# A change to a kernel

A Trainium2 kernel in raw Bass. Each change is traced through the code before it is run; then its result is given, and at the end why.

## The reference

~~~python
import numpy as np
import jax
import jax.numpy as jnp
def _softmax(x, axis=-1):
    return jax.nn.softmax(x, axis=axis)
def _gelu(x):
    return jax.nn.gelu(x, approximate=True)
def _silu(x):
    return jax.nn.silu(x)
def _sigmoid(x):
    return jax.nn.sigmoid(x)
def _layernorm(x, axis=-1, eps=1e-05):
    m = jnp.mean(x, axis=axis, keepdims=True)
    v = jnp.var(x, axis=axis, keepdims=True)
    return (x - m) / jnp.sqrt(v + eps)
def _scatter_add(tgt, idx, src, axis=0):
    return tgt.at[idx].add(src)
def _segment_sum(src, seg, n):
    return jax.ops.segment_sum(src, seg, n)
kernel_name = 'mk_adj_resnorm_d2_adj_r2_380c8d'
def setup_inputs(seed: int=0):
    np.random.seed(seed)
    _w = jnp.asarray
    def _rec_inputs():
        import jax
        import jax.numpy as jnp
        _gk = jax.random.key(seed)
        x = -0.0004776 + 1.001 * jax.random.normal(jax.random.fold_in(_gk, 1), (2048, 512), jnp.float32)
        _a = jax.random.bernoulli(jax.random.fold_in(_gk, 2), 0.00195312, (2048, 2048))
        _a = jnp.logical_or(_a, jnp.eye(2048, dtype=bool))
        _af = _a.astype(jnp.float32)
        adj = _af
        return (x, adj)
    x, adj = _rec_inputs()
    def _L0_gnn_setup():
        import jax, jax.numpy as jnp
        import numpy as np
        N, H, E, HEADS = (1500, 512, 10000, 8)
        DK = H // HEADS
        key = jax.random.key(seed)
        k1, k2, k3, k4 = jax.random.split(key, 4)
        inst_feature = jax.random.normal(k1, (N, H), dtype=jnp.float32)
        rel_pair_index = jax.random.randint(k2, (E, 2), 0, N, dtype=jnp.int64)
        agg = jnp.zeros((N, N), dtype=jnp.float32)
        agg = agg.at[rel_pair_index[:, 0], rel_pair_index[:, 1]].set(1.0)
        agg = agg.at[jnp.arange(N), jnp.arange(N)].set(1.0)
        std = float(np.sqrt(2.0 / (H + DK)))
        Wq = jax.random.normal(k3, (H, H), dtype=jnp.float32) * std
        Wk = jax.random.normal(k4, (H, H), dtype=jnp.float32) * std
        bq = jnp.zeros((H,), dtype=jnp.float32)
        bk = jnp.zeros((H,), dtype=jnp.float32)
        return {'inst_feature': inst_feature, 'aggregator_matrix': agg, 'rel_pair_index': rel_pair_index, 'Wq': Wq, 'bq': bq, 'Wk': Wk, 'bk': bk}
    _L0_gnn_all = _L0_gnn_setup()
    _L0_gnn_in = {k: v for k, v in _L0_gnn_all.items() if k in ('rel_pair_index', 'Wq', 'bq', 'Wk', 'bk')}
    del _L0_gnn_all
    def _L1_gnn_setup():
        import jax, jax.numpy as jnp
        import numpy as np
        N = 2048
        D_IN = 512
        H = 16
        DH = D_IN // H
        ALPHA = 0.2
        MASK_VAL = -65500.0
        key = jax.random.key(seed)
        ks = jax.random.split(key, 7)
        x = jax.random.normal(ks[0], (N, D_IN), dtype=jnp.float32)
        adj = jax.random.randint(ks[1], (N, N), 0, 2).astype(jnp.float32)
        s = 1.0 / np.sqrt(D_IN)
        W_seq = jax.random.normal(ks[2], (D_IN, D_IN), dtype=jnp.float32) * s
        a1 = jax.random.normal(ks[3], (DH,), dtype=jnp.float32) / np.sqrt(DH)
        a2 = jax.random.normal(ks[4], (DH,), dtype=jnp.float32) / np.sqrt(DH)
        W_out = jax.random.normal(ks[5], (D_IN, D_IN), dtype=jnp.float32) * s
        b_out = jax.random.normal(ks[6], (D_IN,), dtype=jnp.float32) * 0.01
        return {'x': x, 'adj': adj, 'W_seq': W_seq, 'a1': a1, 'a2': a2, 'W_out': W_out, 'b_out': b_out}
    _L1_gnn_all = _L1_gnn_setup()
    _L1_gnn_in = {k: v for k, v in _L1_gnn_all.items() if k in ('W_seq', 'a1', 'a2', 'W_out', 'b_out')}
    del _L1_gnn_all
    return {'x': x, 'adj': adj, 'L0_gnn_rel_pair_index': _L0_gnn_in['rel_pair_index'], 'L0_gnn_Wq': _L0_gnn_in['Wq'], 'L0_gnn_bq': _L0_gnn_in['bq'], 'L0_gnn_Wk': _L0_gnn_in['Wk'], 'L0_gnn_bk': _L0_gnn_in['bk'], 'L1_gnn_W_seq': _L1_gnn_in['W_seq'], 'L1_gnn_a1': _L1_gnn_in['a1'], 'L1_gnn_a2': _L1_gnn_in['a2'], 'L1_gnn_W_out': _L1_gnn_in['W_out'], 'L1_gnn_b_out': _L1_gnn_in['b_out']}
def reference(x, adj, L0_gnn_rel_pair_index, L0_gnn_Wq, L0_gnn_bq, L0_gnn_Wk, L0_gnn_bk, L1_gnn_W_seq, L1_gnn_a1, L1_gnn_a2, L1_gnn_W_out, L1_gnn_b_out):
    import jax
    import jax.numpy as jnp
    def _L0_gnn_ref(inst_feature, aggregator_matrix, rel_pair_index, Wq, bq, Wk, bk):
        import jax, jax.numpy as jnp
        import numpy as np
        N, H, E, HEADS = (1500, 512, 10000, 8)
        DK = H // HEADS
        n = inst_feature.shape[0]
        sub = rel_pair_index[:, 0]
        obj = rel_pair_index[:, 1]
        q = (inst_feature[sub] @ Wq.T + bq).reshape(-1, HEADS, DK)
        k = (inst_feature[obj] @ Wk.T + bk).reshape(-1, HEADS, DK)
        att = ((q * k).sum(-1) / np.sqrt(DK)).T.astype(inst_feature.dtype)
        scores = jnp.zeros((HEADS, n, n), dtype=inst_feature.dtype)
        scores = scores.at[:, sub, obj].set(att)
        mask = (1.0 - aggregator_matrix).astype(bool)
        scores = jnp.where(mask[None], -jnp.inf, scores)
        di = jnp.arange(n)
        scores = scores.at[:, di, di].set(1e-07)
        attn = jax.nn.softmax(scores, axis=2)
        aggregator_factor = attn.sum(axis=0) / HEADS
        return aggregator_factor @ inst_feature
    def _L1_gnn_ref(x, adj, W_seq, a1, a2, W_out, b_out):
        import jax, jax.numpy as jnp
        import numpy as np
        N = 2048
        D_IN = 512
        H = 16
        DH = D_IN // H
        ALPHA = 0.2
        MASK_VAL = -65500.0
        seq = (x @ W_seq).reshape(N, H, DH)
        score1 = jnp.einsum('nhd,d->hn', seq, a1)
        score2 = jnp.einsum('nhd,d->hn', seq, a2)
        scores = score1[:, :, None] + score2[:, None, :]
        scores = jax.nn.leaky_relu(scores, negative_slope=ALPHA)
        scores = scores + (1.0 - adj)[None, :, :] * MASK_VAL
        attn = jax.nn.softmax(scores, axis=-1)
        hidden = jnp.einsum('hij,jhd->ihd', attn, seq).reshape(N, D_IN)
        hidden = hidden @ W_out + b_out
        return jax.nn.elu(hidden)
    x = _layernorm(x + _L0_gnn_ref(x, adj, L0_gnn_rel_pair_index, L0_gnn_Wq, L0_gnn_bq, L0_gnn_Wk, L0_gnn_bk), axis=-1)
    x = _layernorm(x + _L1_gnn_ref(x, adj, L1_gnn_W_seq, L1_gnn_a1, L1_gnn_a2, L1_gnn_W_out, L1_gnn_b_out), axis=-1)
    return x
_drawn_inputs = setup_inputs
def setup_inputs(seed=0):
    import zlib
    import numpy as np
    out = dict(_drawn_inputs(seed))
    spreads = {'L0_gnn_bq': (0.0, 2.0), 'L0_gnn_bk': (0.0, 2.0)}
    factors = {'L0_gnn_Wq': 54.134, 'L0_gnn_Wk': 74.306, 'L1_gnn_b_out': 7.141}
    for name, (base, spread) in spreads.items():
        noise = np.random.default_rng([zlib.crc32(name.encode()), seed]).standard_normal(out[name].shape)
        drawn = base * np.exp(spread * noise) if base else spread * noise
        out[name] = jnp.asarray(drawn.astype(out[name].dtype))
    for name, factor in factors.items():
        out[name] = (out[name] * factor).astype(out[name].dtype)
    return out
~~~

## The kernel

This version passes the check below. Parts that the changes do not touch are left out, as marked.

~~~python
from contextlib import ExitStack
import numpy as np
import concourse.bass as bass
from concourse import mybir
ALU = mybir.AluOpType
ACT = mybir.ActivationFunctionType
X = mybir.AxisListType.X
F32 = mybir.dt.float32
F16 = mybir.dt.float16
BF16 = mybir.dt.bfloat16
I32 = mybir.dt.int32
P = 128
class Stage:
    def __init__(self, sem, steps):
        self.sem, self.n, self.at = sem, len(steps), {s: i for i, s in enumerate(steps)}
    def after(self, turn, step):
        return turn * self.n + (self.at[step] + 1)
def two_layer_graph_attention(nc, x, adj, pairs, Wq, bq, Wk, bk, W_seq, a1, a2, W_out, b_out, out):
    N, D = x.shape
    E = pairs.shape[0]
    NB = N // P
    KT = D // P
    H0, H1 = 8, 16
# ... lines 24 to 30 left out
    KE = 5
# ... lines 32 to 36 left out
    with ExitStack() as ctx:
        def sb(name, shape, dt=F32):
            return ctx.enter_context(nc.sbuf_tensor(name, shape, dt))
        def sem(name):
            return ctx.enter_context(nc.semaphore(name))
# ... lines 42 to 60 left out
        ones = sb("ones", [P, P])
        before = sb("before", [P, P])
# ... lines 63 to 86 left out
        deg = sb("deg", [P, 3, NB])
# ... lines 88 to 109 left out
        ps = ctx.enter_context(nc.psum_tensor("ps", [P, 8, 512], F32))
# ... lines 111 to 192 left out
        fin, stored = sem("fin"), sem("stored")
        NCH = -(-T // CH)
        A_dve = Stage(sem("A_dve"), [f"hot{c}" for c in range(NCH)] + ["shift", "so", "idx", "prod", "red", "att",
                      "src", "attp", "diag", "eqs", "both", "any", "first", "keep", "code", "far", "mask", "back",
                      "gidc", "same", "prior", "one", "lead", "mul", "max", "wide", "put", "mrow", "rec", "gid", "end"])
        A_pe = Stage(sem("A_pe"), [f"list{c}" for c in range(NCH)] + ["turn", "qk", "rows", "lead"])
        A_act = Stage(sem("A_act"), ["xT0", "xT1", "k"])
        B_dve = Stage(sem("B_dve"), ["cur", "idx", "hot", "mx", "d", "cap", "S", "one", "rec",
                                     "add", "end"])
        B_pe = Stage(sem("B_pe"), ["sum"])
        B_act = Stage(sem("B_act"), ["exp"])
        C_dve = Stage(sem("C_dve"), ["cur", "curS", "idx", "hot", "sp", "g", "nb", "w", "wx"]
                      + [f"add{b}" for b in range(NB)] + ["end"])
        C_pe = Stage(sem("C_pe"), [f"corr{b}" for b in range(NB)])
        A_pool = Stage(sem("A_pool"), ["first"])
        O1_pool = Stage(sem("O1_pool"), ["first"])
        O2_pool = Stage(sem("O2_pool"), ["first"])
        O1_dve = Stage(sem("O1_dve"), ["cur", "cidx", "end"])
        O2_dve = Stage(sem("O2_dve"), ["cur", "cidx", "blank", "keep", "rec", "end"])
        owner_zero, owner_clear = sem("owner_zero"), sem("owner_clear")
        B_pool = Stage(sem("B_pool"), ["first"])
        C_pool = Stage(sem("C_pool"), ["first"])
        L_dve = Stage(sem("L_dve"), ["seqh", "Fh"] + [f"{k}{j}" for j in range(NB) for k in ("t1_", "t2_", "p_")]
                      + ["rd", "hid", "end"])
        L_pe = Stage(sem("L_pe"), [f"j{j}" for j in range(NB)])
        c_eb = sem("c_eb")
        k_link = sem("k_link")
        cnt_made, cnt_summed, bad_made, bad_summed, flag_made = (
            sem(n) for n in ("cnt_made", "cnt_summed", "bad_made", "bad_summed", "flag_made"))
        span_made, keys_spread, keys_saved, edges_made = (
            sem(n) for n in ("span_made", "keys_spread", "keys_saved", "edges_made"))
        tab_store, e_arg, e_exp, e_mul, e_agg, e_rec, e_hid = (
            sem(n) for n in ("tab_store", "e_arg", "e_exp", "e_mul", "e_agg", "e_rec", "e_hid"))
        e_gather = [sem(f"e_gather{k}") for k in range(GR)]
# ... lines 227 to 233 stand in the diff
            with eng.Fori(0, T) as u:
                with eng.If(u * P < count):
                    body(u)
        def misfits(eng):
            eng.wait_ge(flag_made, 1)
            return eng.value_load(badi[0:1, 0:1], min_val=0, max_val=4 * P)
        def how_many(eng):
            eng.wait_ge(nv_made, 1)
            return eng.value_load(nvali[0:1, 0:1], min_val=0, max_val=T * P)
        def bank(n, width=512):
            return ps[:, n, 0:width]
        RB = ps[:, 5:8, :].rearrange("p a b -> p (a b)")[:, 0:10 * P].rearrange("p (r e) -> p r e", r=10)
        R0 = ps[:, 6:8, :].rearrange("p a (r e) -> p (a r) e", e=P)
        NW = 2 * KT
        def x_again(b):
            return x_soon[:, b, :] if b < 4 else x_late[:, b, :]
        def turn_banks(b):
            k = 2 * (b % 2)
            return ps[:, k:k + 2, :].rearrange("p a c -> p (a c)").bitcast(F16).rearrange("p (j i) -> p j i", j=NB)
        seq = part(arenaA, 0, [NB, D])
        hid = seq
        x1 = ax
        Wseq = part(stage, 0, [KT, D])
        xT = part(stage, 2304, [2, KT, P])
        eT = part(arenaB, 0, [2, N])
        p_raw = part(arenaB, 0, [N])
        p_buf = part(arenaB, N, [2, N])
        seqh = part(arenaB, 3 * N, [NB, D1 + 1])
        eB = part(stage, 0, [2, N])
        ekb = sb("ekb", [P, NB, KW], F16)
        erow = sb("erow", [P, NB * KE])
        eidx = sb("eidx", [P, NB * KE], I32)
        eend = sb("eend", [P, 2, NB])
        bad = sb("bad", [P, 4])
# ... lines 268 to 280 left out
        sden = sb("sden", [P, 2, H1])
        s12 = part(scores, 0, [NB, 2, H1])
        gm = sb("gm", [P, 3, H1])
# ... lines 284 to 299 left out
        sa = part(arenaB, 2 * NB * KE * H1, [4, NB, H1])
# ... lines 301 to 304 left out
        def _(sp):
# ... lines 306 to 329 left out
            sp.dma_start(a12[:, 0, :], a1.rearrange("(o d) -> o d", o=1).to_broadcast([P, D1])).then_inc(c_a12, 16)
            sp.dma_start(a12[:, 1, :], a2.rearrange("(o d) -> o d", o=1).to_broadcast([P, D1])).then_inc(c_a12, 16)
# ... lines 332 to 355 left out
            with sp.If(misfit < 1):
                sp.dma_start(Wo, W_out.rearrange("(b p) d -> p b d", p=P)).then_inc(o_load, 16)
                sp.dma_start(bo3[0:3, :], b_out.rearrange("(o d) -> o d", o=1).to_broadcast([3, D])).then_inc(o_load, 16)
            for b in range(NB):
# ... lines 360 to 362 left out
                sp.dma_start(seqtab[b * P:(b + 1) * P, 0:D], seq[:, b, :]).then_inc(tab_store, 16)
            with sp.If(0 < misfit):
# ... lines 365 to 370 left out
                sp.dma_start(eB[:, 0, :], etab[0, 0:1, :].to_broadcast([P, N])).then_inc(c_eb, 16)
                sp.dma_start(eB[:, 1, :], etab[1, 0:1, :].to_broadcast([P, N])).then_inc(c_eb, 16)
                with sp.Fori(1, H1) as h:
                    sp.wait_ge(L_dve.sem, L_dve.after(h - 1, f"t2_{NB - 1}"))
                    sp.dma_start(eB[:, 0, :], etab[0, bass.ds(h, 1), :].to_broadcast([P, N])).then_inc(c_eb, 16)
                    sp.dma_start(eB[:, 1, :], etab[1, bass.ds(h, 1), :].to_broadcast([P, N])).then_inc(c_eb, 16)
# ... lines 377 to 385 left out
        def _(pool):
            g = nc.gpsimd
            g.memset(ident[:], 0.0).then_inc(masks, 1)
            g.memset(ones[:], 1.0).then_inc(masks, 1)
# ... lines 390 to 400 left out
            g.affine_select(out=before[:], in_=ones[:], compare_op=ALU.is_gt, fill=0.0, base=0,
                            pattern=[[-1, P]], channel_multiplier=1).then_inc(masks, 1)
            g.affine_select(out=below[:], in_=ones[:], compare_op=ALU.is_gt, fill=0.0, base=0,
# ... lines 404 to 416 left out
            def pass_gate(k, stage, step):
                g.tensor_tensor(gate[:, k:k + 1], ones[:, 0:1], ones[:, 1:2], ALU.mult).then_inc(stage.sem, 1)
# ... lines 419 to 494 left out
        def _(pe):
# ... lines 496 to 505 left out
            def multiply(b, lo, hi):
# ... lines 507 to 510 left out
                for j in range(lo, hi):
                    if b == 0:
                        pe.wait_ge(low_done, j + 1)
                    for w in range(2):
                        ins = t.matmul(bank(4 + b % 2), adjT[:, b, j, :], xsplit[:, w, j, :],
# ... lines 516 to 518 left out
            def turn_weights():
                pe.wait_ge(c_w, 32)
                for g in range(NW):
                    if g >= 2:
                        pe.wait_ge(w_evac_a, g - 1)
                    for n in range(4):
                        ins = t.transpose(bank(6 + g % 2)[:, n * P:(n + 1) * P],
                                          Wraw[:, g // KT, n, (g % KT) * P:(g % KT + 1) * P], ident[:])
                    ins.then_inc(w_turned, 1)
            def pair_offsets():
# ... lines 529 to 531 left out
                t.matmul(ps[:, 6, 1:2], ones[:], nval[:, 1:2], start=True, stop=True).then_inc(off_made, 1)
# ... lines 533 to 537 left out
            def pair_turn():
                pe.wait_ge(c_so, 32)
                for w in range(2):
                    for k in range(KT):
                        ins = t.transpose(bank(6 + w)[:, k * P:(k + 1) * P], xso[:, w, k * P:(k + 1) * P], ident[:])
                ins.then_inc(so_turned, 1)
            def pair_qk():
                pe.wait_ge(so_evac, 2)
                pe.wait_ge(c_b, 32)
                for w in range(2):
                    for k in range(KT):
                        t.matmul(bank(6 + w), xsoT[:, w, k, :], WT[:, w, k, :], start=(k == 0), stop=False)
                    ins = t.matmul(bank(6 + w), ones[0:1, :], bqk[0:1, w, :], start=False, stop=True)
                ins.then_inc(qk_made, 1)
            def pair_rows():
# ... lines 553 to 555 left out
                for to, k in ((6, 0), (7, 512), (0, 1024)):
                    n = min(512, 10 * P - k)
                    t.matmul(ps[:, to, 0:n], ones[:], flat[:, k:k + n], start=True, stop=True)
                pe.wait_ge(ue_made, 1)
                t.transpose(ps[:, 1, 0:P], Ue[:], ident[:]).then_inc(rows_made, 1)
            def pair_sums():
                pe.wait_ge(cnt_made, 1)
                pe.wait_ge(u_saved, 1)
                t.matmul(ps[:, 1, 144:160], Up[:], deg[:, 2, :], start=True, stop=True)
# ... lines 565 to 570 left out
            def count_rows():
                t.matmul(ps[:, 3, 0:NB], below[:], mv[:, :, 0], start=True, stop=True)
                t.matmul(ps[:, 3, NB:2 * NB], ones[:], mv[:, :, 0], start=True, stop=True).then_inc(cnt_summed, 1)
# ... lines 574 to 597 left out
            def loop_a(u):
# ... lines 599 to 611 left out
                for w in range(2):
                    for k in range(KT):
                        t.matmul(bank(3 + w), xsoT[:, w, k, :], WT[:, w, k, :], start=(k == 0), stop=False)
                    ins = t.matmul(bank(3 + w), ones[0:1, :], bqk[0:1, w, :], start=False, stop=True)
# ... lines 616 to 618 left out
                for k in range(0, 10 * P, 512):
                    n = min(512, 10 * P - k)
                    ins = t.matmul(ps[:, 5 + k // 512, 0:n], ones[:], flat[:, k:k + n], start=True, stop=True)
# ... lines 622 to 633 left out
            def loop_c(u):
                pe.wait_ge(C_dve.sem, C_dve.after(u, "wx"))
                for b in range(NB):
                    if b >= 8:
                        pe.wait_ge(C_dve.sem, C_dve.after(u, f"add{b - 8}"))
                    t.matmul(bank(b % 8), wide[:, b * P:(b + 1) * P], xso[:, 0, :],
# ... lines 640 to 647 left out
            def correct(b):
                if b >= 2:
                    pe.wait_ge(summed, b - 1)
                for w in range(2):
                    ins = t.matmul(bank(4 + b % 2), wide0[:, b * P:(b + 1) * P], xwh[:, w, :],
                                   start=(w == 0), stop=(w == 1))
                ins.then_inc(corr_made, 1)
            def turn_x1(b):
# ... lines 656 to 658 left out
                for k in range(KT):
                    ins = t.transpose(bank(b % 2)[:, k * P:(k + 1) * P], x1[:, b, k * P:(k + 1) * P], ident[:])
                ins.then_inc(x_turned, 1)
            def make_seq(b):
# ... lines 663 to 665 left out
                for k in range(KT):
                    ins = t.matmul(bank(2 + b % 2), xT[:, b % 2, k, :], Wseq[:, k, :], start=(k == 0),
# ... lines 668 to 675 left out
            def spread_keys(b):
# ... lines 677 to 680 left out
                for k in range(KE):
                    ins = t.matmul(ps[:, 7, k * KW:(k + 1) * KW], span[:, b % 2, k * P:(k + 1) * P], ek[:, b, :],
                                   start=True, stop=True, skip_group_check=True)
                ins.then_inc(keys_spread, 1)
            def turn_hidden(b):
                if b >= 2:
                    pe.wait_ge(h_evac, b - 1)
                for k in range(KT):
                    ins = t.transpose(bank(4 + b % 2)[:, k * P:(k + 1) * P], hid[:, b, k * P:(k + 1) * P], ident[:])
                ins.then_inc(h_turned, 1)
            def project(b, parts):
# ... lines 692 to 699 left out
                for k in range(KT):
                    t.matmul(bank(6 + b % 2), hT[:, b % 2, k, :], Wo[:, k, :], start=(k == 0), stop=False)
                if parts:
                    ins = t.matmul(bank(6 + b % 2), minus[0:3, :], bo3s[0:3, :], start=False, stop=True)
                else:
                    ins = t.matmul(bank(6 + b % 2), ones[0:1, :], bo[0:1, :], start=False, stop=True)
                ins.then_inc(z_made, 1)
            def pe_dense():
# ... lines 708 to 712 left out
                        ins = t.transpose(ps[0:H1, b // 4, (b % 4) * P:(b % 4 + 1) * P], EF[:, k, b, :], ident[:])
                    ins.then_inc(s1_turned, 1)
                pe.wait_ge(s1_saved, 2)
                with pe.Fori(0, H1) as h:
                    for j in range(NB):
                        pe.wait_ge(L_dve.sem, L_dve.after(h, f"p_{j}"))
                        for b in range(NB):
                            ins = t.matmul(ps[:, b // 8, (b % 8) * (D1 + 1):(b % 8 + 1) * (D1 + 1)],
                                           p_buf[:, j % 2, b * P:(b + 1) * P], seqh[:, j, :],
                                           start=(j == 0 and b % 8 == 0), stop=(j == NB - 1), skip_group_check=True)
                        ins.then_inc(L_pe.sem, 1)
            def pe_sum_flags():
                pe.wait_ge(bad_made, 1)
                t.matmul(ps[:, 3, 64:65], ones[:], bad[:, 3:4], start=True, stop=True).then_inc(bad_summed, 1)
            def pe_first_norm():
                pe.wait_ge(pairs_ready, 1)
                pe.wait_ge(flag_made, 1)
                pe.wait_ge(ax_saved, NB)
                correct(0)
                correct(1)
                turn_x1(0)
                pe.wait_ge(l1_load, 16)
                pe.wait_ge(wa_made, 2)
                for b in range(NB):
                    if b + 2 < NB:
                        correct(b + 2)
                    if b + 1 < NB:
                        turn_x1(b + 1)
                    make_seq(b)
                    if b >= 1:
                        spread_keys(b - 1)
                spread_keys(NB - 1)
                pe.wait_ge(g_part, 1)
                t.transpose(ps[0:H1, 6, 0:P], gm[:, 0, :], ident[:]).then_inc(g_turned, 1)
# ... lines 747 to 752 stand in the diff
                    for b in range(NB):
                        if b >= 2:
                            pe.wait_ge(e_hid, b - 1)
# ... lines 756 to 769 stand in the diff
                        pe.wait_ge(e_hid, b + 1)
                        turn_hidden(b)
                        project(b, True)
                with pe.If(0 < misfit):
                    pe_dense()
                    pe.wait_ge(L_dve.sem, L_dve.n * H1)
                    for b in range(NB):
                        turn_hidden(b)
                        project(b, False)
            count = how_many(pe)
            with pe.If(count < P + 1):
                pe_sum_flags()
                pe_first_norm()
                pe_second_layer()
            with pe.If(P < count):
                pe_sum_flags()
                pe_many_pairs(count)
                pe_first_norm()
                pe_second_layer()
        @block.scalar
        def _(act):
            s = nc.scalar
            def cast_row(b):
                act.wait_ge(c_row[b % 2], 16 * (b // 2 + 1))
                if b >= 2:
                    act.wait_ge(row_turned, 2 * (b - 1))
                    act.wait_ge(row_listed, b - 1)
                s.activation(arowh[:, b % 2, :], arow[:, b % 2, :], ACT.Identity,
                             accum_out=deg[:, 0, b:b + 1]).then_inc(row_cast, 1)
            def high(b):
                s.copy(xsplit[:, 0, b, :], x_in[:, b, :]).then_inc(high_done, 1)
            def save_turned(b):
                for k in range(2):
                    act.wait_ge(row_turned, 2 * b + k + 1)
                    s.copy(adjT[:, b, 8 * k:8 * k + 8, :], turn_banks(b)[:, 8 * k:8 * k + 8, :]).then_inc(row_evac, 1)
            def save_ax(b):
                act.wait_ge(ax_made, b + 1)
                s.copy(ax[:, b, :], bank(4 + b % 2)).then_inc(ax_saved, 1)
# ... lines 808 to 818 left out
            def block_step(b):
                if b + 1 < NB:
                    cast_row(b + 1)
                if b == 14:
                    act.wait_ge(qk_made, 1)
                    s.copy(ksb, bank(7)).then_inc(k_saved, 1)
# ... lines 825 to 831 left out
                if b == 3:
                    for g in range(NW):
                        act.wait_ge(w_turned, g + 1)
                        s.copy(WT[:, g // KT, g % KT, :], bank(6 + g % 2)).then_inc(w_evac_a, 1)
                if b == 13:
                    act.wait_ge(so_turned, 1)
                    for w in range(2):
                        s.copy(xsoT[:, w].rearrange("p k e -> p (k e)"), bank(6 + w)).then_inc(so_evac, 1)
            def last_rows():
# ... lines 841 to 843 left out
                s.activation(pe8[:, 3, :], pe8[:, 2, :], ACT.Exp).then_inc(ex8_made, 1)
                s.activation(pe8[:, 4, :], pe8[:, 0, :], ACT.Exp, scale=-1.0).then_inc(ex8_made, 1)
                s.activation(pe8[:, 5, :], pe8[:, 0, :], ACT.Exp, scale=-1.0, bias=bias[:, 0:1]).then_inc(ex8_made, 1)
# ... lines 847 to 851 left out
            def loop_a(u):
                act.wait_ge(A_pe.sem, A_pe.after(u, "turn"))
                for w in range(2):
                    s.copy(xsoT[:, w].rearrange("p k e -> p (k e)"), bank(1 + w)).then_inc(A_act.sem, 1)
                act.wait_ge(A_pe.sem, A_pe.after(u, "qk"))
                s.copy(ksbm, bank(4)).then_inc(A_act.sem, 1)
            def loop_b(u):
                act.wait_ge(B_dve.sem, B_dve.after(u, "cap"))
                s.activation(attv[:, 1, :], attv[:, 0, :], ACT.Exp).then_inc(B_act.sem, 1)
            count = how_many(act)
            with act.If(P < count):
# ... lines 863 to 867 left out
                s.activation(rt[:, 1], rt[:, 0], ACT.Exp, scale=-1.0).then_inc(e_made, 1)
                s.activation(rt[:, 2], rt[:, 0], ACT.Exp, scale=-1.0, bias=bias[:, 0:1]).then_inc(e_made, 1)
# ... lines 870 to 881 left out
            def save_xT(b):
# ... lines 883 to 885 left out
                s.copy(xT[:, b % 2].rearrange("p k e -> p (k e)"), bank(b % 2)).then_inc(x_evac, 1)
            def save_seq(b):
                act.wait_ge(seq_out, b + 1)
                s.copy(seq[:, b, :], bank(2 + b % 2)).then_inc(seq_saved, 1)
# ... lines 890 to 893 left out
                if b % 4 == 0 and b >= 8:
                    act.wait_ge(edges_made, b // 4 - 1)
                s.copy(kbuf[:, b % 8].rearrange("p k c -> p (k c)"), ps[:, 7, 0:KE * KW]).then_inc(keys_saved, 1)
            act.wait_ge(pairs_ready, 1)
            for b in range(3):
                scale_x(b)
            root(0)
            for b in range(NB):
                if b + 3 < NB:
                    scale_x(b + 3)
                if b + 1 < NB:
                    root(b + 1)
                save_xT(b)
                if b >= 1:
                    save_seq(b - 1)
                if b >= 2:
                    save_keys(b - 2)
            save_seq(NB - 1)
            save_keys(NB - 2)
            save_keys(NB - 1)
            def copy_turned(b):
                act.wait_ge(h_turned, b + 1)
                if b >= 2:
                    act.wait_ge(z_made, b - 1)
                s.copy(hT[:, b % 2].rearrange("p k e -> p (k e)"), bank(4 + b % 2)).then_inc(h_evac, 1)
            def elu_part(b):
                act.wait_ge(z_made, b + 1)
                if b >= 2:
                    act.wait_ge(z_used, b - 1)
                s.activation(zt[:, b % 2, :], bank(6 + b % 2), ACT.Relu, scale=-1.0).then_inc(z_neg, 1)
                act.wait_ge(z_neg, b + 1)
                s.activation(ze[:, b % 2, :], zt[:, b % 2, :], ACT.Exp, scale=-1.0).then_inc(z_exp, 1)
            def last_roots(lo, hi):
                act.wait_ge(var_made, NB + hi)
# ... lines 928 to 940 stand in the diff
                        elu_part(b - 4)
                last_roots(0, NB - 4)
                for b in range(NB - 4, NB - 2):
                    elu_part(b)
                for b in range(NB - 2, NB):
                    copy_turned(b)
                    elu_part(b)
                s.activation(gate[:, 5:6], bias[:, 1:2], ACT.Sqrt)
                last_roots(NB - 4, NB)
            with act.If(0 < misfit):
                act.wait_ge(args_made, 1)
                for k in range(2):
                    s.activation(EF[:, k], z[:, k], ACT.Exp).then_inc(exps_made, 1)
                act.wait_ge(args_made, 2)
                s.activation(EF[:, 2], z[:, 0], ACT.Exp).then_inc(exps_made, 1)
                s.activation(EF[:, 3], z[:, 0], ACT.Exp, scale=SLOPE).then_inc(exps_made, 1)
                for k in range(2):
                    act.wait_ge(s1_turned, k + 1)
                    s.copy(eT[0:H1, k, :], ps[0:H1, 0:4, :].rearrange("p a b -> p (a b)")).then_inc(s1_saved, 1)
                for b in range(NB):
                    copy_turned(b)
                    elu_part(b)
                last_roots(0, NB - 4)
                last_roots(NB - 4, NB)
        @block.vector
        def _(dve):
            v = nc.vector
            links = [0]
            def link(ins):
                links[0] += 1
                ins.then_inc(link_d, 1)
                dve.wait_ge(link_d, links[0])
            v.memset(cur[:], 0.0)
            v.memset(pr[:], 0).then_inc(cleared, 1)
# ... lines 975 to 982 left out
            def listing(b):
# ... lines 984 to 995 left out
                v.tensor_tensor_reduce(junk, arowh[:, b % 2, b * P:(b + 1) * P], identh[:], 1.0, 0.0,
                                       ALU.mult, ALU.add, deg[:, 1, b:b + 1]).then_inc(row_listed, 1)
            def score_weights(step):
                k = step // 2
                if step % 2 == 0:
                    link(v.tensor_tensor(wtmp.rearrange("p k h d -> p (k h) d"),
                                         Wse.rearrange("p k (h d) -> p (k h) d", h=H1),
                                         a12[:, k, :].unsqueeze(1).to_broadcast([P, KT * H1, D1]), ALU.mult))
# ... lines 1004 to 1020 left out
            def place_pairs():
# ... lines 1022 to 1025 left out
                v.tensor_tensor(ohot8, c8[:, 0, :].unsqueeze(2).to_broadcast([P, 8, P]),
                                iota[:, 0:P].unsqueeze(1).to_broadcast([P, 8, P]), ALU.is_equal).then_inc(hot8_made, 1)
# ... lines 1028 to 1037 left out
            def attend():
                dve.wait_ge(k_saved, 1)
                link(v.tensor_tensor(prod, bank(6), ksb, ALU.mult))
# ... lines 1041 to 1047 left out
                v.tensor_tensor(diag, ident[:].unsqueeze(1).to_broadcast([P, 10, P]),
                                rowsrc[:].unsqueeze(2).to_broadcast([P, 10, P]), ALU.mult).then_inc(diag_made, 1)
            def weigh_pairs():
# ... lines 1051 to 1054 left out
                v.tensor_tensor(prod8[:, 0:6], R0[:, 2:8, :], same.unsqueeze(1).to_broadcast([P, 6, P]), ALU.mult)
                link(v.tensor_tensor(prod8[:, 6:8], ps[:, 0, 0:2 * P].rearrange("p (r e) -> p r e", r=2),
                                     same.unsqueeze(1).to_broadcast([P, 2, P]), ALU.mult))
# ... lines 1058 to 1069 left out
            def lone_rows():
                dve.wait_ge(cnt_made, 1)
                dve.wait_ge(akeep_made, 1)
                link(v.tensor_scalar(lone[:, 0, :], deg[:, 2, :], LONE, 1.0, ALU.mult, ALU.add))
                link(v.reciprocal(lone[:, 1, :], lone[:, 0, :]))
                link(v.tensor_scalar_mul(lone[:, 0, :], lone[:, 1, :], LONE))
            def share_pairs():
# ... lines 1077 to 1082 left out
                link(v.reciprocal(pe8[:, 6, :], pe8[:, 2, :]))
# ... lines 1084 to 1089 left out
                v.tensor_tensor(vsel[:], lead3[:].unsqueeze(2).to_broadcast([P, 3, NB]),
                                bsel[:].unsqueeze(1).to_broadcast([P, 3, NB]), ALU.mult).then_inc(vsel_made, 1)
# ... lines 1092 to 1096 left out
            def measure():
# ... lines 1098 to 1101 left out
                v.tensor_reduce(bad[:, 1:2], deg[:, 2, :], X, ALU.max)
                link(v.tensor_reduce(bad[:, 2:3], ps[:, 3, NB:2 * NB], X, ALU.max))
                v.tensor_tensor(eend[:, 1, :], eend[:, 0, :], deg[:, 2, :], ALU.add)
# ... lines 1105 to 1108 left out
            def weigh_rows():
# ... lines 1110 to 1112 left out
                link(v.tensor_tensor(lone[:], lone[:], tmp[:].unsqueeze(1).to_broadcast([P, 2, NB]), ALU.mult))
                v.tensor_tensor(nbw[:], lone[:, 0, :], sums[:, 1, :], ALU.add)
                link(v.tensor_tensor(selfw[:, 0, :], lone[:, 1, :], sums[:, 2, :], ALU.add))
                link(v.tensor_tensor(lone[:, 0, :], nbw[:], deg[:, 1, :], ALU.mult))
# ... lines 1117 to 1144 left out
            def all_listed():
                v.tensor_scalar_add(ek[:, :, 17], rowid[:, 0:1].to_broadcast([P, NB]), 1.0)
                dve.wait_ge(row_cast, NB)
                dve.wait_ge(row_listed, NB)
                v.tensor_tensor(deg[:, 2, :], deg[:, 0, :], deg[:, 1, :], ALU.subtract)
                v.tensor_tensor(mv[:, :, 0], deg[:, 0, :], deg[:, 1, :], ALU.subtract).then_inc(cnt_made, 1)
# ... lines 1151 to 1153 left out
            def as_slot(tile):
                return tile[:].unsqueeze(1)
            def loop_a(u):
# ... lines 1157 to 1159 left out
                for c in range(NCH):
# ... lines 1161 to 1163 left out
                    v.tensor_tensor(ohot[:, c % 2, 0:n, :], pos[:, c * CH:c * CH + n].unsqueeze(2).to_broadcast([P, n, P]),
                                    iota[:, 0:P].unsqueeze(1).to_broadcast([P, n, P]), ALU.is_equal).then_inc(S.sem, 1)
# ... lines 1166 to 1172 left out
                v.tensor_tensor(prodm, bank(3), ksbm, ALU.mult).then_inc(S.sem, 1)
# ... lines 1174 to 1181 left out
                v.tensor_tensor(diagm, ident[:].unsqueeze(1).to_broadcast([P, 10, P]),
                                rowsrc[:].unsqueeze(2).to_broadcast([P, 10, P]), ALU.mult).then_inc(S.sem, 1)
# ... lines 1184 to 1212 left out
                v.tensor_tensor(prod8m, RB[:, 2:10, :], same.unsqueeze(1).to_broadcast([P, H0, P]),
# ... lines 1214 to 1280 left out
            def loop_c(u):
# ... lines 1282 to 1299 left out
                for b in range(NB):
                    dve.wait_ge(C_pe.sem, C_pe.after(u, f"corr{b}"))
                    v.tensor_tensor(ax[:, b, :], ax[:, b, :], bank(b % 8), ALU.add).then_inc(S.sem, 1)
                own(f"add{NB - 1}")
                v.memset(wv[:, 3:4], 0.0).then_inc(S.sem, 1)
            def many_pairs(count):
# ... lines 1306 to 1330 left out
                tie(v.tensor_tensor(selfw[:, 1, :], deg[:, 2, :], racc[:, :, H0], ALU.subtract))
                dve.wait_ge(e_made, 2)
                tie(v.tensor_tensor(rt[:, 3], rt[:, 1], selfw[:, 1, :].unsqueeze(2).to_broadcast([P, NB, H0]), ALU.mult))
                tie(v.tensor_tensor(rt[:, 3], rt[:, 3], rt[:, 2], ALU.add))
                tie(v.tensor_tensor(rt[:, 3], rt[:, 3], racc[:, :, 0:H0], ALU.add))
                tie(v.reciprocal(rt[:, 0], rt[:, 3]))
# ... lines 1337 to 1342 left out
                tie(v.tensor_tensor(selfw[:, 1, :], tab[:, :, H0], deg[:, 1, :], ALU.mult))
# ... lines 1344 to 1364 left out
            def sum_rows(b):
# ... lines 1366 to 1369 left out
                v.tensor_tensor(ax[:, b, :], ax[:, b, :], bank(4 + b % 2), ALU.add).then_inc(summed, 1)
# ... lines 1371 to 1375 left out
            def norm_rows(b):
                dve.wait_ge(root_made, b + 1)
                link(v.reciprocal(rstd[:, 1, b:b + 1], rstd[:, 0, b:b + 1]))
# ... lines 1379 to 1393 left out
            def pick_edges(c):
# ... lines 1395 to 1400 left out
                link(v.tensor_tensor(pick[:, 0], kiota.unsqueeze(1).to_broadcast([P, 4 * KE, 16]),
                                     spot[:, 0].unsqueeze(2).to_broadcast([P, 4 * KE, 16]), ALU.is_equal))
# ... lines 1403 to 1412 left out
                if b + 1 < NB:
                    norm_rows(b + 1)
                if b >= 1:
                    save_scores(b - 1)
                make_key_span(b)
                if b + 2 < NB:
                    sum_rows(b + 2)
                if b in (7, 11, 15):
                    pick_edges(b // 4 - 1)
            save_scores(NB - 1)
            def add_elu(b):
                dve.wait_ge(z_exp, b + 1)
                link(v.scalar_tensor_tensor(zt2[:, b % 2, :], bank(6 + b % 2), 0.0, ze[:, b % 2, :], ALU.max, ALU.add))
                v.scalar_tensor_tensor(x1[:, b, :], zt2[:, b % 2, :], -1.0, x1[:, b, :], ALU.add,
                                       ALU.add).then_inc(z_used, 1)
                dve.wait_ge(z_used, b + 1)
                measure_rows(b)
            dve.wait_ge(s12_saved, NB)
            v.tensor_reduce(gm[:, 0, :], s12[:, :, 1, :].rearrange("p b h -> p h b"), X, ALU.max).then_inc(g_part, 1)
            dve.wait_ge(g_turned, 1)
            link(v.tensor_reduce(gm[0:H1, 2, 0:1], ps[0:H1, 6, 0:P], X, ALU.max))
            v.tensor_scalar(gm[0:H1, 1, :], ident[0:H1, 0:H1], gm[0:H1, 2, 0:1], None, ALU.mult).then_inc(g_diag, 1)
            pick_edges(3)
            dve.wait_ge(g_all, 1)
            link(v.tensor_copy(M2[:], ps[:, 7, 0:H1]))
            mB = M2[:].unsqueeze(1).to_broadcast([P, NB, H1])
            def last_scales(k, lo, hi):
                dve.wait_ge(last_root, k + 1)
                link(v.reciprocal(rstd[:, 1, lo:hi], rstd[:, 0, lo:hi]))
            def last_norms(lo, hi):
                for b in range(lo, hi):
                    v.tensor_scalar(x1[:, b, :], x1[:, b, :], mv[:, b, 0:1], rstd[:, 1, b:b + 1], ALU.subtract,
                                    ALU.mult).then_inc(fin, 1)
            def by_head(rows):
# ... lines 1447 to 1464 stand in the diff
                v.tensor_tensor(sa[:, 1], s12[:, :, 0, :], mB, ALU.add).then_inc(self_arg, 1)
                dve.wait_ge(self_arg, 1)
                v.scalar_tensor_tensor(sa[:, 2], sa[:, 0], SLOPE, sa[:, 0], ALU.mult, ALU.max).then_inc(self_arg, 1)
                dve.wait_ge(self_arg, 2)
                v.scalar_tensor_tensor(sa[:, 3], sa[:, 1], SLOPE, sa[:, 1], ALU.mult, ALU.max).then_inc(self_arg, 1)
                dve.wait_ge(self_arg, 4)
                v.tensor_tensor(sa[:, 0], sa[:, 2], sa[:, 3], ALU.subtract).then_inc(self_arg, 1)
                dve.wait_ge(self_arg, 5)
                v.tensor_scalar_min(sa[:, 1], sa[:, 0], 0.0).then_inc(self_made, 1)
            def largest(c):
                rows = "p b (k h) -> p (b k) h"
                some = mxe[:, 4 * c:4 * c + 4]
                v.tensor_tensor(some.rearrange(rows, k=KE), s1e[:, 4 * c:4 * c + 4].rearrange(rows, k=KE),
                                M2[:].unsqueeze(1).to_broadcast([P, 4 * KE, H1]), ALU.add).then_inc(mxe_made, 1)
                dve.wait_ge(mxe_made, 2 * c + 1)
# ... lines 1480 to 1486 stand in the diff
                for b in range(NB):
                    dve.wait_ge(e_gather[b % GR], 16 * KE * (b // GR + 1))
                    first, most = (w[:, b].rearrange("p (k h) -> p k h", k=KE) for w in (s1e, mxe))
                    a0, a1_, a2_ = (earg[:, n].rearrange("p (k h) -> p k h", k=KE) for n in range(3))
                    if b >= 1:
                        dve.wait_ge(e_exp, b)
                    v.tensor_tensor(a0, first, G[:, b % GR, :, D:D + H1], ALU.add).then_inc(sp_arg, 1)
                    dve.wait_ge(sp_arg, 4 * b + 1)
                    v.scalar_tensor_tensor(a1_, a0, SLOPE, a0, ALU.mult, ALU.max).then_inc(sp_arg, 1)
                    dve.wait_ge(sp_arg, 4 * b + 2)
                    if b % 4 == 0:
                        dve.wait_ge(mxe_made, b // 2 + 2)
                    v.tensor_tensor(a0, a1_, most, ALU.subtract).then_inc(sp_arg, 1)
                    dve.wait_ge(sp_arg, 4 * b + 3)
                    v.tensor_scalar_min(a2_, a0, 0.0).then_inc(e_arg, 1)
# ... lines 1502 to 1528 stand in the diff
                add_elu(NB - 4)
                last_norms(2, 7)
                add_elu(NB - 3)
                last_norms(7, NB - 4)
                add_elu(NB - 2)
                add_elu(NB - 1)
                last_scales(1, NB - 4, NB)
                last_norms(NB - 4, NB)
            def dense():
                ties = [0]
                def tie(ins):
                    ties[0] += 1
                    ins.then_inc(e_link, 1)
                    dve.wait_ge(e_link, ties[0])
                tie(v.tensor_tensor(EF[:, 0], s12[:, :, 0, :], mB, ALU.add))
                tie(v.scalar_tensor_tensor(EF[:, 1], EF[:, 0], SLOPE, EF[:, 0], ALU.mult, ALU.max))
                tie(v.tensor_tensor(z[:, 0], EF[:, 0], EF[:, 1], ALU.subtract))
                v.scalar_tensor_tensor(z[:, 1], EF[:, 0], SLOPE, EF[:, 1], ALU.mult, ALU.subtract).then_inc(args_made, 1)
                dve.wait_ge(exps_made, 1)
                v.tensor_tensor(z[:, 0], s12[:, :, 1, :], mB, ALU.subtract).then_inc(args_made, 1)
                dve.wait_ge(exps_made, 4)
                dve.wait_ge(s1_store, 32)
                dve.wait_ge(seq_saved, NB)
                dve.wait_ge(tab_store, 32 * NB)
                tie(v.memset(seqh[:, :, D1:D1 + 1], 1.0))
                with dve.Fori(0, H1) as h:
                    L = L_dve
                    def own(step):
                        dve.wait_ge(L.sem, L.after(h, step))
                    v.tensor_scalar_mul(seqh[:, :, 0:D1], seq[:, :, bass.ds(h * D1, D1)], 1.0).then_inc(L.sem, 1)
                    v.tensor_scalar_mul(Fh.unsqueeze(3), EF[:, 2:4, :, bass.ds(h, 1)], 1.0).then_inc(L.sem, 1)
                    own("Fh")
                    dve.wait_ge(c_eb, 32 * (h + 1))
                    for j in range(NB):
                        v.tensor_scalar(p_raw, eB[:, 0, :], Fh[:, 0, j:j + 1], None, ALU.mult).then_inc(L.sem, 1)
# ... lines 1564 to 1575 left out
                    v.reciprocal(rden.unsqueeze(3), O[:, :, :, D1:D1 + 1]).then_inc(L.sem, 1)
                    own("rd")
                    for a in range(2):
                        ins = v.tensor_tensor(hid[:, 8 * a:8 * a + 8, bass.ds(h * D1, D1)], O[:, a, :, 0:D1],
                                              rden[:, a, :].unsqueeze(2).to_broadcast([P, 8, D1]), ALU.mult)
                    ins.then_inc(L.sem, 1)
                    own("hid")
# ... lines 1583 to 1617 left out
~~~

## The check

Each version is built for the chip and then run in the instruction-level simulator with its race detector on. The run must end, and the outputs must be finite and agree with the reference within bounds. A version can fail by a data race, a semaphore race, a deadlock, NaN or inf, wrong values, a read of memory that it has not written, or a refusal by the build. The simulator fills memory that was never written with NaN and refuses most reads of bytes that still belong to an earlier tile. The race detector takes semaphore waits and drains, with what follows from them, as order. Queue order serves between TensorE's matmuls and transposes, except in the row-tile case below; on another engine it does not order a compute instruction's write after an earlier compute instruction's read, whatever the distance. It also counts as data races, when nothing orders them, two engines on one PSUM bank and 32-partition quadrant, reads included; two matmuls from different row tiles of one tiling mode into one bank and quadrant; and two Pool instructions in which different Q7 cores both read or both write the same 16 partitions, the cores being counted from each operand's start partition. A wait on an engine's compute instruction covers its earlier compute instructions. Most reads of SBUF or PSUM bytes last written under another tensor's name are refused, padding included.

## Change 1, to the kernel above

~~~diff
--- before.py
+++ after.py
@@ -227,7 +227,7 @@
         sp_arg = sem("sp_arg")
         s1_split, mxe_made = sem("s1_split"), sem("mxe_made")
         self_arg, self_made, self_exp, self_kept = (sem(n) for n in ("self_arg", "self_made", "self_exp", "self_kept"))
-        e_own, e_den, e_sum = sem("e_own"), sem("e_den"), sem("e_sum")
+        e_own, primed = sem("e_own"), sem("primed")
         seq_out = sem("seq_out")
         e_link = sem("e_link")
         def every_tile(eng, body, count):
@@ -747,6 +747,9 @@
                 pe.wait_ge(g_diag, 1)
                 pe.wait_ge(keys_saved, NB)
                 t.matmul(ps[:, 7, 0:H1], ones[0:H1, :], gm[0:H1, 1, :], start=True, stop=True).then_inc(g_all, 1)
+                for k in range(2):
+                    ins = t.matmul(ps[:, k, 0:H1], ones[0:H1, :], gm[0:H1, 1, :], start=True, stop=True)
+                ins.then_inc(primed, 1)
             def pe_second_layer():
                 misfit = misfits(pe)
                 with pe.If(misfit < 1):
@@ -756,14 +759,13 @@
                             turn_hidden(b - 2)
                         if b >= 3:
                             project(b - 3, True)
-                        if b >= 2:
-                            pe.wait_ge(e_rec, b - 1)
+                        pe.wait_ge(e_own, b + 1)
                         for k in range(KE):
                             pe.wait_ge(e_mul, b * KE + k + 1)
                             t.matmul(bank(2 + b % 2), ehot[:, b % 2, k, :], G[:, b % GR, k, 0:D],
-                                     start=(k == 0), stop=(k == KE - 1))
+                                     start=False, stop=(k == KE - 1), skip_group_check=True)
                             ins = t.matmul(ps[:, b % 2, 0:H1], ehot[:, b % 2, k, :], G[:, b % GR, k, D:D + H1],
-                                           start=(k == 0), stop=(k == KE - 1), skip_group_check=True)
+                                           start=False, stop=(k == KE - 1), skip_group_check=True)
                         ins.then_inc(e_agg, 1)
                     project(NB - 3, True)
                     for b in range(NB - 2, NB):
@@ -928,13 +930,12 @@
                 s.activation(rstd[:, 0, lo:hi], mv[:, lo:hi, 1], ACT.Sqrt, bias=bias[:, 1:2]).then_inc(last_root, 1)
             misfit = misfits(act)
             with act.If(misfit < 1):
+                act.wait_ge(self_made, 1)
+                s.activation(sa[:, 2], sa[:, 1], ACT.Exp).then_inc(self_exp, 1)
                 for b in range(NB):
                     act.wait_ge(e_arg, b + 1)
                     s.activation(G[:, b % GR, :, D:D + H1], earg[:, 2].rearrange("p (k h) -> p k h", k=KE),
                                  ACT.Exp).then_inc(e_exp, 1)
-                    if b == 0:
-                        act.wait_ge(self_made, 1)
-                        s.activation(sa[:, 2], sa[:, 1], ACT.Exp).then_inc(self_exp, 1)
                     if b >= 2:
                         copy_turned(b - 2)
                     if b >= 4:
@@ -1447,18 +1448,16 @@
                 return rows.rearrange("p (h d) -> p h d", h=H1)
             def own_share(b):
                 dve.wait_ge(self_kept, 1)
-                v.tensor_tensor(by_head(hid[:, b, :]), by_head(seq[:, b, :]),
+                if b >= 2:
+                    dve.wait_ge(e_hid, b - 1)
+                v.tensor_copy(ps[:, b % 2, 0:H1], selfp[:, b])
+                v.tensor_tensor(by_head(bank(2 + b % 2)), by_head(seq[:, b, :]),
                                 selfp[:, b].unsqueeze(2).to_broadcast([P, H1, D1]), ALU.mult).then_inc(e_own, 1)
             def finish(b):
                 dve.wait_ge(e_agg, b + 1)
-                v.tensor_tensor(sden[:, b % 2], ps[:, b % 2, 0:H1], selfp[:, b], ALU.add).then_inc(e_den, 1)
-                dve.wait_ge(e_own, b + 1)
-                v.tensor_tensor(hid[:, b, :], hid[:, b, :], bank(2 + b % 2), ALU.add).then_inc(e_sum, 1)
-                dve.wait_ge(e_den, b + 1)
-                v.reciprocal(sden[:, b % 2], sden[:, b % 2]).then_inc(e_rec, 1)
-                dve.wait_ge(e_sum, b + 1)
+                v.reciprocal(sden[:, b % 2], ps[:, b % 2, 0:H1]).then_inc(e_rec, 1)
                 dve.wait_ge(e_rec, b + 1)
-                v.tensor_tensor(by_head(hid[:, b, :]), by_head(hid[:, b, :]),
+                v.tensor_tensor(by_head(hid[:, b, :]), by_head(bank(2 + b % 2)),
                                 sden[:, b % 2].unsqueeze(2).to_broadcast([P, H1, D1]), ALU.mult).then_inc(e_hid, 1)
             def self_args():
                 v.tensor_tensor(sa[:, 0], s12[:, :, 0, :], s12[:, :, 1, :], ALU.add).then_inc(self_arg, 1)
@@ -1480,7 +1479,12 @@
                 v.scalar_tensor_tensor(some, some, SLOPE, some, ALU.mult, ALU.max).then_inc(mxe_made, 1)
             def sparse():
                 dve.wait_ge(edges_made, NB // 4)
+                self_args()
                 largest(0)
+                dve.wait_ge(primed, 1)
+                dve.wait_ge(self_exp, 1)
+                v.tensor_tensor(selfp, sa[:, 2], deg[:, 1, :].unsqueeze(2).to_broadcast([P, NB, H1]),
+                                ALU.mult).then_inc(self_kept, 1)
                 dve.wait_ge(seq_made, NB)
                 dve.wait_ge(x_evac, NB)
                 dve.wait_ge(tab_store, 32 * NB)
@@ -1502,27 +1506,19 @@
                     for k in range(KE):
                         v.tensor_scalar(ehot[:, b % 2, k, :], iota[:, 0:P], erow[:, b * KE + k:b * KE + k + 1], None,
                                         ALU.is_equal)
-                    if b == 1:
-                        dve.wait_ge(self_exp, 1)
-                        v.tensor_tensor(selfp, sa[:, 2], deg[:, 1, :].unsqueeze(2).to_broadcast([P, NB, H1]),
-                                        ALU.mult).then_inc(self_kept, 1)
-                    if b >= 1:
-                        own_share(b - 1)
+                    own_share(b)
                     dve.wait_ge(e_exp, b + 1)
                     v.memset(wv[:, 3:4], 0.0).then_inc(sp_arg, 1)
                     for k in range(KE):
                         g3 = G[:, b % GR, k, 0:D].rearrange("p (h d) -> p h d", h=H1)
                         v.tensor_tensor(g3, g3, G[:, b % GR, k, D:D + H1].unsqueeze(2).to_broadcast([P, H1, D1]),
                                         ALU.mult).then_inc(e_mul, 1)
-                    if b == 0:
-                        self_args()
                     if b >= 1:
                         finish(b - 1)
                     if 1 <= b < 4:
                         largest(b)
                     if b >= 4:
                         add_elu(b - 4)
-                own_share(NB - 1)
                 finish(NB - 1)
                 last_scales(0, 0, NB - 4)
                 last_norms(0, 2)
~~~

### Trace

1. Hunks in order.
   - Semaphores: `e_den` and `e_sum` go, `primed` comes, and `e_own` and `e_rec` stay.
   - `pe_first_norm`: two matmuls with `start=True` into `ps[:, 0, 0:H1]` and `ps[:, 1, 0:H1]`, then `primed`.
   - `pe_second_layer`: the wait on `e_rec` becomes a wait on `e_own, b + 1`. Both matmul streams (banks 2/3 and 0/1) get `start=False`, and the one into banks 2/3 also gets `skip_group_check=True`.
   - ScalarE: the exp of `sa[:, 1]` moves in front of the loop.
   - `own_share(b)`: writes `selfp[:, b]` into bank b%2 and the own contribution into bank 2+b%2.
   - `finish(b)`: a reciprocal straight from PSUM, then a product of PSUM with `sden` into `hid`.
   - `sparse`: `self_args()` and `selfp` move to the start. `own_share(b)` replaces `own_share(b - 1)`, and the tail call goes.

2. Do the matmuls add onto the VectorE seed? The Trainium skill says that VectorE writes neither set nor clear the written bits. A matmul without `first_mm` adds where a bit is set and overwrites where it is clear, so a nonzero seed needs set bits.
   - Banks 0/1: the priming matmul clears the bank's bits over four quadrants, then sets columns 0 to 15 on all 128 partitions (M = 128 from `ones[0:H1, :]`). The aggregation touches just those columns.
   - Banks 2/3 have no priming matmul. Their last printed writers are `make_seq(14)` and `make_seq(15)`, with `t.matmul(bank(2 + b % 2), ...)`. `D` is 512, so all 512 columns and four quadrants are set.

3. Does anything clear those bits later? `turn_hidden` uses banks 4/5 and `project` uses 6/7. `pe_sum_flags` writes `ps[:, 3, 64:65]`, but before `pe_first_norm`. `spread_keys` and the `g_all` matmul use bank 7, and the `gm` transpose uses bank 6. The aggregation matmuls only set bits, so bits last through b=15. The rest of `make_seq` is left out; its printed target fills the whole bank. Seeds are therefore added to, not overwritten.

4. Can the priming matmul meet another engine in banks 0/1? ScalarE reads them in `save_xT`, the last at b=15. The PE has passed `pe.wait_ge(keys_saved, NB)`, whose last increment is in `save_keys(NB - 1)`, after every `save_xT` and `save_seq` on ScalarE. A wait on an engine's compute instruction covers its earlier compute instructions, so both reads are ended. `gm[0:H1, 1, :]` is covered by `g_diag`.

5. First trip, b=0. VectorE waits for `primed` 1, `self_exp` 1 and, in `own_share`, `self_kept` 1. `tensor_copy` goes to bank 0, the product to bank 2, and `e_own` becomes 1. ScalarE's last reading of bank 2 is `save_seq(14)`, before the last `keys_saved`, hence before `primed`. The PE then passes `e_own` 1. That increment sits on the second write and covers the `tensor_copy` before it, so both seeds have landed.

6. b=1 uses banks 1 and 3. `primed` sits on the k=1 matmul, bank 1; bank 3 was read by `save_seq(15)`, also covered. While VectorE seeds 1 and 3, the PE may work in 0 and 2: different banks, no collision.

7. b=2 reuses 0 and 2. VectorE read them in `finish(0)`, issued in trip 1, and queue order does not protect a later write. `dve.wait_ge(e_hid, 1)` does: `e_hid` is on the last op of `finish(0)`, and the reciprocal before it is covered too. The PE lost its `e_rec` wait. It now waits for `e_own` 3, which follows that `e_hid` wait, so the reads are ordered transitively. At b=15: `e_hid` 14 comes from `finish(13)`, issued in trip 14; then `e_own` 16.

8. Which waits vanished from `finish`? `e_own`: `hid` is `seq`, so writing `hid[:, b, :]` must follow `own_share(b)` reading `seq[:, b, :]`. `e_agg, b + 1` implies the PE passed `e_own, b + 1`, which restores that order. `e_den` and `e_sum` guarded ops that no longer exist. `sden[:, b % 2]` was last read by `finish(b - 2)`; `own_share(b)` waited on its `e_hid`. The new reciprocal reaches its reader through `e_rec, b + 1`.

9. Cycle search. PE trip b needs `e_own` b+1, issued in VectorE trip b ahead of `e_exp`; that needs `e_hid` b-1 from trip b-1, needing `e_agg` b-1 from PE trip b-2. It always points backward. ScalarE now waits for `self_made` first; VectorE produces it in `self_args()` before any wait on ScalarE's loop, then waits for `self_exp`. `primed` needs nothing from the second layer. The tail `finish(15)` needs `e_agg` 16, whose seed was made in trip 15. No cycle appears.

10. `self_args()` now runs before the waits on `seq_made`, `x_evac` and `tab_store`. Could `sa` (in `arenaB`, floats 2560 to 3583) still be in use? VectorE has waited for `g_all`, which follows `g_diag` and `keys_saved` NB, and `link` on `M2` covers its own later work, `pick_edges(3)` included. So the PE, ScalarE and VectorE uses of the first layer are done. `s12` is complete by `s12_saved`. Inside, `self_arg` reaches 5 before the last op, and ScalarE's overwrite of `sa[:, 2]` follows `self_made`.

11. `selfp` is also written before `tab_store`. Its declaration is left out, so an alias with a DMA source cannot be judged. `primed` covers compute users; its readers wait for `self_kept`.

12. Operand rules: the new seed ops read SBUF and write PSUM, which VectorE may do with 4-byte elements, and `ps` is F32. `finish` has one PSUM input beside `sden`. The PSUM input is a free-dimension view of [16, 32] within one 2 KiB bank. The priming K is 16 on both operands. No lower precision is introduced.

13. In the misfit branch `primed` is simply unread. `pe_dense` transposes and accumulates in banks 0/1 afterwards on the same engine, with `start=True` on the first matmul of each bank, so the extra writes leave no trace in the result.

14. Values: bank b%2 ends as self weight plus summed weights, bank 2+b%2 as own share plus aggregate. The quotient is the same expression as before, summed in another order.

15. Weighing: no fault follows from the printed lines. The riskiest new access is the unprimed accumulation onto seeds in banks 2/3, closed by full-width `make_seq` matmuls at b=14 and 15. Next is the reuse of seeded banks, closed by `dve.wait_ge(e_hid, b - 1)`. The remaining doubt is the unseen placement of `selfp`. The forecast is a pass.

Verdict before the run: it passes the check (chance of passing: 83 in 100).

### Result

The version passed the check. It also gave the right result on a Trainium2 chip.

## Why change 1 passed

A near version produced NaN or inf:

~~~text
NonfiniteError: sden has 3072 nonfinite elements, 4.6875%
~~~

From that version to this one:

~~~diff
--- before.py
+++ after.py
@@ -228,5 +228,5 @@
         s1_split, mxe_made = sem("s1_split"), sem("mxe_made")
         self_arg, self_made, self_exp, self_kept = (sem(n) for n in ("self_arg", "self_made", "self_exp", "self_kept"))
-        e_own = sem("e_own")
+        e_own, primed = sem("e_own"), sem("primed")
         seq_out = sem("seq_out")
         e_link = sem("e_link")
@@ -748,4 +748,7 @@
                 pe.wait_ge(keys_saved, NB)
                 t.matmul(ps[:, 7, 0:H1], ones[0:H1, :], gm[0:H1, 1, :], start=True, stop=True).then_inc(g_all, 1)
+                for k in range(2):
+                    ins = t.matmul(ps[:, k, 0:H1], ones[0:H1, :], gm[0:H1, 1, :], start=True, stop=True)
+                ins.then_inc(primed, 1)
             def pe_second_layer():
                 misfit = misfits(pe)
@@ -1479,4 +1482,5 @@
                 self_args()
                 largest(0)
+                dve.wait_ge(primed, 1)
                 dve.wait_ge(self_exp, 1)
                 v.tensor_tensor(selfp, sa[:, 2], deg[:, 1, :].unsqueeze(2).to_broadcast([P, NB, H1]),
~~~

The weakest point is a seed written by VectorE into PSUM and then accumulated on with `start=False`. The deciding rule is a skill-page one: VectorE sets no written bits, and a matmul without `first_mm` adds only where the bit is set. In banks 2/3 the last writer is `make_seq`, 512 columns wide. In banks 0/1 the last writer before the added lines is `turn_x1`: four transposes of 128 columns. If each clears the bank's bits, as a first matmul does, the last leaves only columns 384 to 511 set, so 0 to 15 are clear. The two matmuls into `ps[:, k, 0:H1]` set them, and `dve.wait_ge(primed, 1)` puts the seed after.

The near version lacks only these lines and their semaphore. There the k=0 aggregation would overwrite the self weight, a row without neighbours would sum to 0, and its reciprocal would be inf. The counts fit a read of `sden` broadcast to [128, 16, 32]: 65536 elements, and 3072 is 6 rows of 512, or 4.6875%. The message names neither block nor instruction; block 0 or 1 is likely, since the aggregation itself then sets the bits for later blocks.

The trace in hindsight. Step 2 decided it, with step 3: bits set by priming in columns 0 to 15 of banks 0/1 and by `make_seq` over all 512 columns of banks 2/3, and kept through b=15. It did not work out what `turn_x1` leaves in banks 0/1, which is why priming is needed. Recounted: `sa` is floats 2560 to 3583, and `e_hid` 14 comes from `finish(13)` in trip 14. Step 3 rested in part on the left-out rest of `make_seq`, step 11 on the left-out place of `selfp`; the pass shows no harm from either in the simulator, and the right result on the chip shows none there.

To carry over. When a matmul chain is changed to accumulate onto a VectorE seed in PSUM, find the last TensorE writer of exactly those columns and check that no later start in the same bank and quadrants cleared their bits.
